# A change to a kernel

A Trainium2 kernel in raw Bass for eight cores. Each change is traced through the code before it is run; then its result is given, and at the end why.

## The inputs

From the reference program:

~~~python
kernel_name = 'mk_prb_d1_jaxref_1024_a4d800'
def setup_inputs(seed: int = 0):
    np.random.seed(seed)
    _w = jnp.asarray
    def _L0_attn_setup():
        import jax, jax.numpy as jnp
        import numpy as np
        B, S, H = (2, 8192, 1024)
        NUM_HEADS = 16
        HEAD_DIM = H // NUM_HEADS
        KERNEL = 7
        DILATION = 1
        SCALE = 1.0 / np.sqrt(HEAD_DIM)
        key = jax.random.key(seed)
        ks = jax.random.split(key, 9)
        init = 0.02
        return {'hidden_states': jax.random.normal(ks[0], (B, S, H), dtype=jnp.float32), 'w_q': jax.random.normal(ks[1], (H, H), dtype=jnp.float32) * init, 'b_q': jnp.zeros((H,), dtype=jnp.float32), 'w_k': jax.random.normal(ks[2], (H, H), dtype=jnp.float32) * init, 'b_k': jnp.zeros((H,), dtype=jnp.float32), 'w_v': jax.random.normal(ks[3], (H, H), dtype=jnp.float32) * init, 'b_v': jnp.zeros((H,), dtype=jnp.float32), 'w_o': jax.random.normal(ks[4], (H, H), dtype=jnp.float32) * init, 'b_o': jnp.zeros((H,), dtype=jnp.float32)}
    _L0_attn_in = _L0_attn_setup()
    def _L0_ffn_setup():
        import jax, jax.numpy as jnp
        import numpy as np
        EPS = 1e-05
        @jax.custom_vjp
        def ste_quantize(w):
            scale = jnp.maximum(jnp.mean(jnp.abs(w)), EPS)
            return jnp.clip(jnp.round(w / scale), -1.0, 1.0)
        def _ste_fwd(w):
            return (ste_quantize(w), None)
        def _ste_bwd(_, g):
            return (g,)
        ste_quantize.defvjp(_ste_fwd, _ste_bwd)
        key = jax.random.key(seed)
        k1, k2 = jax.random.split(key)
        x = jax.random.normal(k1, (8, 8192, 1024), dtype=jnp.float32)
        weight = jax.random.normal(k2, (1024, 1024), dtype=jnp.float32) * 0.02
        return {'x': x, 'weight': weight}
    _L0_ffn_in = _L0_ffn_setup()
    _d = {
        "L0_attn_hidden_states": _L0_attn_in["hidden_states"],
        "L0_attn_w_q": _L0_attn_in["w_q"],
        "L0_attn_b_q": _L0_attn_in["b_q"],
        "L0_attn_w_k": _L0_attn_in["w_k"],
        "L0_attn_b_k": _L0_attn_in["b_k"],
        "L0_attn_w_v": _L0_attn_in["w_v"],
        "L0_attn_b_v": _L0_attn_in["b_v"],
        "L0_attn_w_o": _L0_attn_in["w_o"],
        "L0_attn_b_o": _L0_attn_in["b_o"],
        "L0_ffn_weight": _L0_ffn_in["weight"],
    }
    _x0 = _d["L0_attn_hidden_states"]
    _d["L0_attn_hidden_states"] = jax.random.normal(jax.random.fold_in(jax.random.key(seed), 1), (2, 16384, 1024), dtype=_x0.dtype)
    del _x0
    return _d
~~~

## The kernel

This version passes the check below. Lines that stand in the diff are not repeated here, as marked.

~~~python
import contextlib
import ml_dtypes
import numpy as np
import concourse.bass as bass
import concourse.mybir as mybir
from concourse.bass_utils import run_bass_kernel_spmd
F32 = mybir.dt.float32
BF16 = mybir.dt.bfloat16
AF = mybir.ActivationFunctionType
ALU = mybir.AluOpType
AX = mybir.AxisListType
H = 1024
NH = 16
NC = 8
OWN = 4096
TQ = 122
KW = 128
# ... lines 18 to 29 stand in the diff
        self.count = {}
        self.point = {}
        self.seen = {e: {} for e in self.items}
    def do(self, eng, f, key=None):
        sem = None
        if key is not None:
            sem = eng
            self.count[sem] = self.count.get(sem, 0) + 1
            self.point[key] = (sem, self.count[sem])
        self.items[eng].append((f, sem, 1))
    def dma(self, eng, slot, f, key):
        self.count[slot] = self.count.get(slot, 0) + 16
        self.point[key] = (slot, self.count[slot])
        self.items[eng].append((f, slot, 16))
    def need(self, eng, *keys):
        for key in keys:
            sem, value = self.point[key]
            if self.seen[eng].get(sem, 0) < value:
                self.seen[eng][sem] = value
                self.items[eng].append((None, sem, value))
def build_program():
    nc = bass.Bass("TRN2", target_bir_lowering=False)
    x_h = nc.dram_tensor("x", [ROWS, H], F32, kind="ExternalInput").ap()
    w_h = {n: nc.dram_tensor(n, [H, H], F32, kind="ExternalInput").ap()
           for n in ("wq", "wk", "wv", "wo", "wft")}
    bias_h = nc.dram_tensor("bias", [128, 24], F32, kind="ExternalInput").ap()
    bo_h = nc.dram_tensor("bo", [128, H], F32, kind="ExternalInput").ap()
    id_h = nc.dram_tensor("idm", [128, 128], BF16, kind="ExternalInput").ap()
    mk_h = nc.dram_tensor("mk", [128, 3 * KW], F32, kind="ExternalInput").ap()
# ... lines 59 to 65 stand in the diff
        def sb(name, cols, dt):
            return st.enter_context(nc.sbuf_tensor(name, [128, cols], dt))
# ... lines 68 to 76 stand in the diff
        sm = [sb(f"sm{k}", 8 * KW, F32) for k in range(2)]
# ... lines 78 to 86 stand in the diff
        bias = sb("bias_sb", 24, F32)
        bq8 = sb("bq8", 8, F32)
        bvb = sb("bvb", 8 * 128, BF16)
        ones = sb("ones", 128, F32)
        cst = sb("cst", 4, F32)
        bst = [sb(f"bst{k}", 12, F32) for k in range(2)]
        mv = [sb(f"mv{k}", 4, F32) for k in range(2)]
        nmx = [sb(f"nmx{k}", 8, F32) for k in range(2)]
        den = [sb(f"den{k}", 8, F32) for k in range(2)]
        rec = [sb(f"rec{k}", 8, F32) for k in range(2)]
        wab = sb("wab", 16, F32)
        p_p, p_s, p_f = ps("p_p", 512 * NP), ps("p_s"), ps("p_f")
        p_a = ps("p_a", 512)
# ... lines 100 to 113 stand in the diff
                q.dma("gpsimd", f"{n}{half}", lambda e, k=k: e.dma_start(
                    w_b[n][:, 4 * k * H:(4 * k + 4) * H].rearrange("p (c n) -> p c n", c=4, n=H)[:, :, cols],
                    w_h[n][512 * k:512 * k + 512, cols].rearrange("(c p) n -> p c n", c=4, p=128)),
                    ("w", n, half))
        def constant_load():
            q.dma("sync", "cb", lambda e: e.dma_start(bias[:, :], bias_h[:, :]), "bias")
            q.dma("sync", "cm", lambda e: e.dma_start(mk[:, :], mk_h[:, :]), "mk")
        def consts():
            q.do("vector", lambda e: e.memset(ones[:, :], 1.0))
# ... lines 123 to 128 stand in the diff
            q.do("vector", lambda e: e.tensor_scalar_mul(bq8[:, :], bias[:, 0:8], 0.125), "bq8")
# ... lines 130 to 192 stand in the diff
            jobs[0] += 1
# ... lines 194 to 246 stand in the diff
                q.point[("v", i)] = q.point[("pj", n)]
            v_open[(i, jh)] = (n, bank)
        def v_evict(i, jh):
            n, bank = v_open.pop((i, jh))
            q.need("scalar", ("pj", n))
            if i >= 2:
                q.need("scalar", ("av", i - 2, 1))
            q.do("scalar", lambda e: e.copy(v_sb[i % 2][:, 512 * jh:512 * jh + 512], bank), ("pev", n))
# ... lines 255 to 262 stand in the diff
                for par in range(2):
# ... lines 264 to 272 stand in the diff
            return t[0:n, :].rearrange("p (h n) -> p h n", h=8, n=KW)
        def mask_max(i, hf):
            mt = 0 if i == 0 else (2 if i == NW - 1 else 1)
            q.need("vector", ("s", i, hf), "mk")
            if i >= 1:
                q.need("vector", ("en", i - 1, hf))
            q.do("vector", lambda e: e.tensor_tensor(
                heads(sm[hf]), heads(p_s),
                mk[0:TQ, KW * mt:KW * mt + KW][:, None, :].broadcast_to([TQ, 8, KW]),
                ALU.add), ("sadd", i, hf))
            q.need("vector", ("sadd", i, hf))
            if i >= 1:
                q.need("vector", ("exp", i - 1, hf))
            q.do("vector", lambda e: e.tensor_reduce(
                nmx[hf][0:TQ, :], heads(sm[hf]), AX.X, ALU.max, negate=True), ("nmx", i, hf))
        def exps(i, hf, of=range(8)):
            q.need("scalar", ("nmx", i, hf))
            if i >= 1:
                q.need("scalar", ("rec", i - 1, hf))
            for h in of:
                q.do("scalar", lambda e, h=h: e.activation(
                    sm[hf][0:TQ, KW * h:KW * h + KW], sm[hf][0:TQ, KW * h:KW * h + KW], AF.Exp,
                    bias=nmx[hf][0:TQ, h:h + 1], accum_out=den[hf][0:TQ, h:h + 1]),
                    ("exp", i, hf) if h == 7 else None)
        def weights(i, hf):
            q.need("vector", ("exp", i, hf))
            q.do("vector", lambda e: e.reciprocal(rec[hf][0:TQ, :], den[hf][0:TQ, :]), ("rec", i, hf))
            q.need("vector", ("rec", i, hf))
            if i >= 1:
                q.need("vector", ("et", i - 1, hf))
            else:
                q.need("vector", "en0")
            q.do("vector", lambda e: e.tensor_tensor(
                heads(en[hf]), heads(sm[hf]),
                rec[hf][0:TQ, :][:, :, None].broadcast_to([TQ, 8, KW]), ALU.mult), ("en", i, hf))
        def e_transpose(i, hf):
            q.need("sync", ("en", i, hf), ("av", i - 1, hf) if i >= 1 else ("ternk", 6))
            q.dma("sync", f"te{hf}", lambda e: e.dma_start_transpose(
                et[hf].rearrange("p (h n) -> p h n", h=8, n=KW), en[hf][:, :]), ("et", i, hf))
        def att_v(i, hf):
            q.need("tensor", ("et", i, hf), ("vsb", i, hf))
            if i >= 1 or hf:
                q.need("tensor", ("att", i, 0) if hf else ("att", i - 1, 1))
            for c in range(4):
                for par in range(2):
                    col, h = TQ * c, 4 * par + c
                    q.do("tensor", lambda e, c=4 * hf + c, par=par, col=col, h=h: e.matmul(
                        p_a[64 * par:64 * par + 64, col:col + TQ],
                        v_sb[i % 2][:, 128 * c + 64 * par:128 * c + 64 * par + 64],
# ... lines 322 to 377 stand in the diff
        def wf_abs(k, by):
            q.need(by, ("wf", k))
            if by == "vector":
                q.do("vector", lambda e: e.tensor_reduce(
                    wab[:, k:k + 1], wf32[k], AX.X, ALU.add, apply_absolute_value=True), ("wabs", k))
            else:
                q.do("scalar", lambda e: e.activation(
                    w_b["wft"][:, k * H:(k + 1) * H], wf32[k], AF.Abs, accum_out=wab[:, k:k + 1]),
                    ("wabs", k))
        def wf_scale():
            q.need("vector", *[("wabs", k) for k in range(8)])
            q.do("vector", lambda e: e.tensor_reduce(
                wab[:, 8:9], wab[:, 0:8], AX.X, ALU.add), "wsum")
            q.need("tensor", "wsum")
            q.do("tensor", lambda e: e.matmul(
                p_f[:, 0:1], ones[:, :], wab[:, 8:9], start=True, stop=True), "wtot")
            q.need("vector", "wtot")
            q.do("vector", lambda e: e.tensor_scalar(
                wab[:, 9:10], p_f[:, 0:1], 1.0 / (H * H), 1e-5, ALU.mult, ALU.max), "wscale")
            q.need("vector", "wscale")
# ... lines 398 to 413 stand in the diff
            q.need("tensor", ("w", "wo", jh), "bvb")
            for k in range(8):
                q.do("tensor", lambda e, k=k: e.matmul(
                    bank, bvb[:, 128 * k:128 * k + 128],
                    w_b["wo"][:, k * H + 512 * jh:k * H + 512 * jh + 512],
                    start=(k == 0), stop=(k == 7)), ("pj", n) if k == 7 else None)
            q.need("vector", ("pj", n), "bo")
            q.do("vector", lambda e: e.tensor_tensor(
                brow[:, 512 * jh:512 * jh + 512], bank, brow[:, 512 * jh:512 * jh + 512],
                ALU.add), ("pev", n))
            q.point["brow"] = q.point[("pev", n)]
# ... lines 425 to 469 stand in the diff
        weight_load("wv", 0)
# ... lines 471 to 530 stand in the diff
                    k_job(b + 1, c)
            if n < NW:
                scores(n, 0)
                mask_max(n, 0)
# ... lines 535 to 575 stand in the diff
                    e.wait_ge(sems[sem], n)
                elif sem is None:
                    f(e)
                else:
                    f(e).then_inc(sems[sem], n)
        @block.sync
        def _(e):
            run(e, q.items["sync"])
        @block.gpsimd
        def _(e):
            run(e, q.items["gpsimd"])
        @block.tensor
        def _(e):
            run(e, q.items["tensor"])
        @block.vector
        def _(e):
            run(e, q.items["vector"])
        @block.scalar
        def _(e):
            run(e, q.items["scalar"])
    return nc
def make_masks(core):
    t = np.arange(128)[:, None]
    j = np.arange(KW)[None, :]
    band = (j >= t) & (j <= t + 6)
    m = np.stack([band, band, band])
    half = NC // 2
    if core % half == 0:
        m[0][:, :3] = False
    if core % half == half - 1:
        m[2][:, OWN + 3 - TQ * (NW - 1):] = False
    add = np.where(m, np.float32(0.0), np.float32(NEG)).astype(np.float32)
    return np.ascontiguousarray(add.transpose(1, 0, 2).reshape(128, 3 * KW))
def kernel(L0_attn_hidden_states, L0_attn_w_q, L0_attn_b_q, L0_attn_w_k, L0_attn_b_k,
           L0_attn_w_v, L0_attn_b_v, L0_attn_w_o, L0_attn_b_o, L0_ffn_weight):
    x = np.ascontiguousarray(np.asarray(L0_attn_hidden_states, dtype=np.float32).reshape(-1, H))
    n_tok = x.shape[0]
    assert n_tok == NC * OWN
    xp = np.concatenate([np.zeros((3, H), np.float32), x,
                         np.zeros((ROWS - OWN - 3, H), np.float32)], axis=0)
    def vec(b):
        return np.asarray(b, np.float32).reshape(8, 128).T
    shared = {
        "wq": np.ascontiguousarray(L0_attn_w_q, dtype=np.float32),
        "wk": np.ascontiguousarray(L0_attn_w_k, dtype=np.float32),
        "wv": np.ascontiguousarray(L0_attn_w_v, dtype=np.float32),
        "wo": np.ascontiguousarray(L0_attn_w_o, dtype=np.float32),
        "wft": np.ascontiguousarray(np.asarray(L0_ffn_weight, np.float32).T),
        "bias": np.ascontiguousarray(np.concatenate(
            [vec(L0_attn_b_q), vec(L0_attn_b_k), vec(L0_attn_b_v)], axis=1)),
        "bo": np.ascontiguousarray(np.broadcast_to(
            np.asarray(L0_attn_b_o, np.float32).reshape(1, H), (128, H))),
    }
    nc = build_program()
    in_maps = []
    for c in range(NC):
        in_maps.append({**shared, "idm": np.eye(128).astype(ml_dtypes.bfloat16), "x": np.ascontiguousarray(xp[c * OWN:c * OWN + ROWS]),
                        "mk": make_masks(c)})
    res = run_bass_kernel_spmd(nc, in_maps, core_ids=list(range(NC)))
    out = np.concatenate([r["out"] for r in res.results], axis=0)
    return out.reshape(2, n_tok // 2, H).astype(np.float32)
~~~

## The check

Each version is built for the chip and then run in the instruction-level simulator with its race detector on. The run must end, and the outputs must be finite and agree with the reference within bounds. A version can fail by a data race, a semaphore race, a deadlock, NaN or inf, wrong values, a read of memory that it has not written, or a refusal by the build. The simulator fills memory that was never written with NaN and refuses most reads of bytes that still belong to an earlier tile.

## Change 1, to the kernel above

~~~diff
--- before.py
+++ after.py
@@ -18,12 +18,27 @@
 NW = 34
 BW = 4
 NB = (NW + BW - 1) // BW
-ROWS = TQ * (NW - 1) + KW + 3
+BQ = BW * TQ
+BK = BQ + KW - TQ
+NL = 33
+NO = OWN // KW
+RT = 5
+RC = RT * KW
+AR = 2 * KW
+ROWS = NL * KW
 NEG = -1.0e30
 def nwin(b):
     return min(BW, NW - BW * b)
 def own_rows(i):
     return min(TQ, OWN - TQ * i)
+def first_tile(b):
+    return BQ * b // KW
+def last_tile(b):
+    return (TQ * (BW * b + nwin(b)) + KW - TQ - 1) // KW
+def out_block(t):
+    return min(b for b in range(NB) if first_tile(b) <= t and t + 1 <= last_tile(b))
+def out_step(t):
+    return (KW * t + KW - 1) // TQ
 class Queues:
     def __init__(self):
         self.items = {e: [] for e in ("sync", "gpsimd", "tensor", "vector", "scalar")}
@@ -59,7 +74,8 @@
     out_h = nc.dram_tensor("out", [OWN, H], F32, kind="ExternalOutput").ap()
     q = Queues()
     NX, NR, NP = 3, 4, 3
-    slots = (["cm", "cb", "ci", "bo"] + [f"{n}{k}" for n in ("wq", "wk", "wv", "wo") for k in range(2)] + [f"x{k}" for k in range(NX)] + [f"r{k}" for k in range(NR)]
+    tile_of = {out_step(t): t for t in range(NO)}
+    slots = (["cm", "cb", "ci", "bo"] + [f"{n}{k}" for n in ("wq", "wk", "wv", "wo") for k in range(2)] + [f"x{k}" for k in range(5)] + [f"r{k}" for k in range(NR)]
              + [f"o{k}" for k in range(NR)] + [f"tx{k}" for k in range(2)] + [f"te{k}" for k in range(2)]
              + [f"f{k}" for k in range(8)])
     with contextlib.ExitStack() as st:
@@ -68,9 +84,9 @@
         def ps(name, cols=1024, dt=F32):
             return st.enter_context(nc.psum_tensor(name, [128, cols], dt))
         w_b = {n: sb(n + "_b", 8 * H, BF16) for n in ("wq", "wk", "wv", "wo", "wft")}
-        xnt = [sb(f"xnt{k}", 8 * BW * KW, BF16) for k in range(3)]
-        qt = [sb(f"qt{k}", 8 * BW * TQ, BF16) for k in range(2)]
-        kt = [sb(f"kt{k}", 8 * BW * KW, BF16) for k in range(2)]
+        xnt = [sb(f"xnt{k}", 8 * RC, BF16) for k in range(3)]
+        qt = [sb(f"qt{k}", 8 * BQ + 8, BF16) for k in range(2)]
+        kt = [sb(f"kt{k}", 8 * BK, BF16) for k in range(2)]
         v_sb = [sb(f"v{k}", H, BF16) for k in range(2)]
         x_sb = [sb(f"x{k}", H, F32) for k in range(NX)]
         xn = [sb(f"xn{k}", H, BF16) for k in range(2)]
@@ -78,9 +94,8 @@
         en = [sb(f"en{k}", 8 * KW, BF16) for k in range(2)]
         et2 = sb("et", 2 * H, BF16)
         et = [et2[:, H * k:H * k + H] for k in range(2)]
-        wst = sb("wst", H, F32)
         idm = sb("idm_sb", 128, BF16)
-        att = [sb(f"att{k}", 8 * TQ, BF16) for k in range(2)]
+        att = sb("att", 8 * AR, BF16)
         xr = [sb(f"xr{k}", H, F32) for k in range(NR)]
         brow = sb("brow", H, F32)
         mk = sb("mk_sb", 3 * KW, F32)
@@ -100,14 +115,13 @@
         p_t = p_a[:, :].bitcast(BF16)
         wf32 = ([xr[k][:, :] for k in range(NR)]
                 + [xnt[2][:, 2 * H * k:2 * H * k + 2 * H].bitcast(F32) for k in range(2)]
-                + [et2[:, :].bitcast(F32), wst[:, :]])
+                + [et2[:, :].bitcast(F32), att[:, :].bitcast(F32)])
         sems = {n: st.enter_context(nc.semaphore("s_" + n))
                 for n in ["sync", "gpsimd", "tensor", "vector", "scalar"] + slots}
         block = st.enter_context(nc.Block())
-        def xw(b, c, w, lo, hi):
-            return xnt[b % 3][:, w * H + c * KW + lo:w * H + c * KW + hi]
-        def block_cols(b, k):
-            return xnt[b % 3][:, :].rearrange("p (w c n) -> p w c n", w=BW, c=8, n=KW)[:, :, k, :]
+        def rows_of(b, c, row, n):
+            lo = c * RC + row - KW * first_tile(b)
+            return xnt[b % 3][:, lo:lo + n]
         def weight_load(n, half):
             cols = slice(512 * half, 512 * half + 512)
             for k in range(2):
@@ -123,6 +137,8 @@
             q.do("vector", lambda e: e.memset(cst[:, 0:1], 1e-5))
             for k in range(2):
                 q.do("vector", lambda e, k=k: e.memset(en[k][:, :], 0.0), "en0")
+            for k in range(2):
+                q.do("vector", lambda e, k=k: e.memset(qt[k][:, 8 * BQ:8 * BQ + 8], 0.0), "qt0")
             q.do("vector", lambda e: e.memset(cst[:, 1:2], -0.5), "cst")
         def bias_forms():
             q.need("vector", "bias")
@@ -130,63 +146,69 @@
             q.do("vector", lambda e: e.tensor_copy(
                 bvb[:, :].rearrange("p (c n) -> p c n", c=8, n=128),
                 bias[:, 16:24][:, :, None].broadcast_to([128, 8, 128])), "bvb")
-        def x_load(i):
-            if i >= NX:
-                q.need("sync", ("xn", i - NX))
-            q.dma("sync", f"x{i % NX}", lambda e: e.dma_start(
-                x_sb[i % NX][:, :], x_h[TQ * i:TQ * i + KW, :]), ("x", i))
-        def layer_norm(i):
-            xs, bs, m = x_sb[i % NX], bst[i % 2], mv[i % 2]
-            q.need("vector", ("x", i), "cst")
+        def x_at(r):
+            return {3: sm[0], 4: sm[1]}.get(r, x_sb[r % NX])
+        def x_load(r):
+            if r >= 5:
+                q.need("sync", ("xn", {6: 0, 7: 1}.get(r, r - NX)))
+            q.dma("sync", f"x{r % 5}", lambda e: e.dma_start(
+                x_at(r)[:, :], x_h[KW * r:KW * r + KW, :]), ("x", r))
+        def stats(r):
+            xs, bs, m = x_at(r), bst[r % 2], mv[r % 2]
+            q.need("vector", ("x", r), "cst")
             for k in range(2):
                 q.do("vector", lambda e, k=k: e.bn_stats(
-                    bs[:, 6 * k:6 * k + 6], xs[:, 512 * k:512 * k + 512]), ("bst", i, k))
-            q.need("vector", ("bst", i, 1))
-            if i >= 2:
-                q.need("vector", ("xn", i - 2))
-            q.do("vector", lambda e: e.bn_aggr(m[:, 0:2], bs[:, 0:12]), ("mv", i))
-            q.need("scalar", ("mv", i))
+                    bs[:, 6 * k:6 * k + 6], xs[:, 512 * k:512 * k + 512]), ("bst", r, k))
+            q.need("vector", ("bst", r, 1))
+            if r >= 2:
+                q.need("vector", ("xn", r - 2))
+            q.do("vector", lambda e: e.bn_aggr(m[:, 0:2], bs[:, 0:12]), ("mv", r))
+        def rstd(r):
+            m = mv[r % 2]
+            q.need("scalar", ("mv", r))
             q.do("scalar", lambda e: e.activation(
-                m[:, 2:3], m[:, 1:2], AF.Ln, bias=cst[:, 0:1]), ("ln", i))
-            q.need("scalar", ("ln", i))
+                m[:, 2:3], m[:, 1:2], AF.Ln, bias=cst[:, 0:1]), ("ln", r))
+            q.need("scalar", ("ln", r))
             q.do("scalar", lambda e: e.activation(
-                m[:, 3:4], m[:, 2:3], AF.Exp, scale=cst[:, 1:2]), ("rstd", i))
-        def normalise(i):
-            b, w = divmod(i, BW)
-            xs, m, xo = x_sb[i % NX], mv[i % 2], xn[i % 2]
-            q.need("vector", ("rstd", i))
-            if i >= 2:
-                q.need("vector", ("txn" if i < 2 * BW + 2 else "xnt", i - 2))
-            if i in (2 * BW, 2 * BW + 1):
-                q.need("vector", "wft")
+                m[:, 3:4], m[:, 2:3], AF.Exp, scale=cst[:, 1:2]), ("rstd", r))
+        def normalise(r):
+            xs, m, xo = x_at(r), mv[r % 2], xn[r % 2]
+            q.need("vector", ("rstd", r))
+            if r >= 2:
+                q.need("vector", *xn_read[r - 2])
             q.do("vector", lambda e: e.tensor_scalar(
-                xo[:, :], xs[:, :], m[:, 0:1], m[:, 3:4], ALU.subtract, ALU.mult), ("xn", i))
-        def xnt_free(eng, i):
-            if 2 * BW <= i < 3 * BW:
-                q.need(eng, ("ternk", 4 + (i - 2 * BW) // 2))
-            if i >= 3 * BW:
-                q.need(eng, ("f", i - 3 * BW), ("v", i - 3 * BW), ("qk", i // BW - 3))
-        def xnt_to(i):
-            b, w = divmod(i, BW)
-            return xnt[b % 3][:, w * H:w * H + H].rearrange("p (c n) -> p c n", c=8, n=KW)
-        def xn_by_dma(i):
-            q.need("sync", ("xn", i))
-            xnt_free("sync", i)
-            q.dma("sync", f"tx{i % 2}", lambda e: e.dma_start_transpose(xnt_to(i), xn[i % 2][:, :]),
-                  ("xnt", i))
-        def xn_by_pe(i):
-            q.need("tensor", ("xn", i), "idm")
+                xo[:, :], xs[:, :], m[:, 0:1], m[:, 3:4], ALU.subtract, ALU.mult), ("xn", r))
+        xn_read = {r: [] for r in range(NL)}
+        def region_free(eng, b):
+            if b == 2:
+                q.need(eng, ("ternk", 4), ("ternk", 5))
+            if b >= 3:
+                t = max(t for t in range(NO) if out_block(t) == b - 3)
+                q.need(eng, ("f", t), ("v", BW * (b - 3) + BW - 1), ("qk", b - 3))
+        def region_at(b, r):
+            lo = KW * (r - first_tile(b))
+            return xnt[b % 3][:, :].rearrange("p (c n) -> p c n", c=8, n=RC)[:, :, lo:lo + KW]
+        def xn_by_dma(b, r):
+            q.need("sync", ("xn", r))
+            region_free("sync", b)
+            q.dma("sync", f"tx{r % 2}", lambda e: e.dma_start_transpose(region_at(b, r), xn[r % 2][:, :]),
+                  ("xnt", b, r))
+            xn_read[r].append(("xnt", b, r))
+        t_last = []
+        def xn_by_pe(r, *blocks):
+            q.need("tensor", ("xn", r), "idm")
             if t_last:
                 q.need("tensor", t_last[-1])
             for c in range(8):
                 q.do("tensor", lambda e, c=c: e.transpose(
-                    p_t[:, KW * c:KW * c + KW], xn[i % 2][:, 128 * c:128 * c + 128], idm[:, :]),
-                    ("txn", i) if c == 7 else None)
-            q.need("scalar", ("txn", i))
-            q.do("scalar", lambda e: e.copy(
-                xnt_to(i), p_t.rearrange("p (c n) -> p c n", c=8, n=KW)), ("xnt", i))
-            t_last.append(("xnt", i))
-        t_last = []
+                    p_t[:, KW * c:KW * c + KW], xn[r % 2][:, 128 * c:128 * c + 128], idm[:, :]),
+                    ("txn", r) if c == 7 else None)
+            xn_read[r].append(("txn", r))
+            for b in blocks:
+                q.need("scalar", ("txn", r))
+                q.do("scalar", lambda e, b=b: e.copy(
+                    region_at(b, r), p_t.rearrange("p (c n) -> p c n", c=8, n=KW)), ("xnt", b, r))
+                t_last.append(("xnt", b, r))
         jobs = [0]
         def next_bank():
             n = jobs[0]
@@ -194,53 +216,55 @@
             if n >= NP:
                 q.need("tensor", ("pev", n - NP))
             return n, p_p[:, 512 * (n % NP):512 * (n % NP) + 512]
+        def tiles_of(b):
+            return range(first_tile(b), last_tile(b) + 1)
         def q_job(b, c):
             n, bank = next_bank()
-            nw = nwin(b)
-            q.need("tensor", ("w", "wq", c // 4), *[("xnt", BW * b + w) for w in range(nw)])
+            m = TQ * nwin(b)
+            q.need("tensor", ("w", "wq", c // 4), *[("xnt", b, r) for r in tiles_of(b)])
             for k in range(8):
                 q.do("tensor", lambda e, k=k: e.matmul(
-                    bank[:, 0:TQ * nw],
+                    bank[:, 0:m],
                     w_b["wq"][:, k * H + 128 * c:k * H + 128 * c + 128],
-                    block_cols(b, k)[:, 0:nw, 3:3 + TQ],
+                    rows_of(b, k, BQ * b + 3, m),
                     start=(k == 0), stop=(k == 7)), ("pj", n) if k == 7 else None)
             q.need("scalar", ("pj", n), "bq8")
             if b >= 2:
                 q.need("scalar", ("s", BW * (b - 2) + BW - 1, 1))
             q.do("scalar", lambda e: e.activation(
-                qt[b % 2][:, c * BW * TQ:c * BW * TQ + TQ * nw], bank[:, 0:TQ * nw], AF.Identity,
+                qt[b % 2][:, c * BQ:c * BQ + m], bank[:, 0:m], AF.Identity,
                 bias=bq8[:, c:c + 1], scale=0.125), ("pev", n))
             q.point[("q", b, c)] = q.point[("pev", n)]
         def k_job(b, c, by="vector"):
             n, bank = next_bank()
-            nw = nwin(b)
-            q.need("tensor", ("w", "wk", c // 4), *[("xnt", BW * b + w) for w in range(nw)])
+            m = TQ * nwin(b) + KW - TQ
+            q.need("tensor", ("w", "wk", c // 4), *[("xnt", b, r) for r in tiles_of(b)])
             for k in range(8):
                 q.do("tensor", lambda e, k=k: e.matmul(
-                    bank[:, 0:KW * nw],
+                    bank[:, 0:m],
                     w_b["wk"][:, k * H + 128 * c:k * H + 128 * c + 128],
-                    block_cols(b, k)[:, 0:nw, :],
+                    rows_of(b, k, BQ * b, m),
                     start=(k == 0), stop=(k == 7)), ("pj", n) if k == 7 else None)
             q.point[("qk", b)] = q.point[("pj", n)]
             q.need(by, ("pj", n), "bias")
             if b >= 2:
                 q.need(by, ("s", BW * (b - 2) + BW - 1, 1))
-            to = kt[b % 2][:, c * BW * KW:c * BW * KW + KW * nw]
+            to = kt[b % 2][:, c * BK:c * BK + m]
             if by == "vector":
                 q.do("vector", lambda e: e.tensor_scalar(
-                    to, bank[:, 0:KW * nw], bias[:, 8 + c:9 + c], None, ALU.add), ("pev", n))
+                    to, bank[:, 0:m], bias[:, 8 + c:9 + c], None, ALU.add), ("pev", n))
             else:
                 q.do("scalar", lambda e: e.activation(
-                    to, bank[:, 0:KW * nw], AF.Identity, bias=bias[:, 8 + c:9 + c]), ("pev", n))
+                    to, bank[:, 0:m], AF.Identity, bias=bias[:, 8 + c:9 + c]), ("pev", n))
             q.point[("k", b, c)] = q.point[("pev", n)]
         v_open = {}
         def v_job(i, jh):
             b, w = divmod(i, BW)
             n, bank = next_bank()
-            q.need("tensor", ("w", "wv", jh), ("xnt", i))
+            q.need("tensor", ("w", "wv", jh), *[("xnt", b, r) for r in tiles_of(b)])
             for k in range(8):
                 q.do("tensor", lambda e, k=k: e.matmul(
-                    bank, xw(b, k, w, 0, KW),
+                    bank, rows_of(b, k, TQ * i, KW),
                     w_b["wv"][:, k * H + 512 * jh:k * H + 512 * jh + 512],
                     start=(k == 0), stop=(k == 7)), ("pj", n) if k == 7 else None)
             if jh == 1:
@@ -255,8 +279,9 @@
             q.point[("vsb", i, jh)] = q.point[("pev", n)]
         def scores(i, hf):
             b, w = divmod(i, BW)
+            q.need("tensor", "qt0")
             for c in range(4 * hf, 4 * hf + 4):
-                q.need("tensor", ("q", b, c), ("k", b, c))
+                q.need("tensor", ("q", b, min(c + 1, 7)), ("k", b, c))
             if i >= 1 or hf:
                 q.need("tensor", ("sadd", i, 0) if hf else ("sadd", i - 1, 1))
             for c in range(4 * hf, 4 * hf + 4):
@@ -264,9 +289,9 @@
                     col = 512 * par + KW * (c % 4)
                     rows = slice(64 * par, 64 * par + 64)
                     q.do("tensor", lambda e, c=c, col=col, rows=rows: e.matmul(
-                        p_s[0:TQ, col:col + KW],
-                        qt[b % 2][rows, c * BW * TQ + w * TQ:c * BW * TQ + w * TQ + TQ],
-                        kt[b % 2][rows, c * BW * KW + w * KW:c * BW * KW + w * KW + KW],
+                        p_s[:, col:col + KW],
+                        qt[b % 2][rows, c * BQ + w * TQ:c * BQ + w * TQ + KW],
+                        kt[b % 2][rows, c * BK + w * TQ:c * BK + w * TQ + KW],
                         start=True, stop=True),
                         ("s", i, hf) if (c % 4 == 3 and par == 1) else None)
         def heads(t, n=TQ):
@@ -322,56 +347,60 @@
                         et[hf][:, KW * h:KW * h + TQ],
                         start=True, stop=True), ("av", i, hf) if (c == 3 and par == 1) else None)
         def att_evict(i, hf):
+            n = own_rows(i)
             q.need("scalar", ("av", i, hf))
-            if i >= 2:
-                q.need("scalar", ("o", i - 2))
-            q.do("scalar", lambda e: e.copy(
-                att[i % 2][:, 4 * TQ * hf:4 * TQ * hf + 4 * TQ], p_a[:, 0:4 * TQ]), ("att", i, hf))
-        def f_proj(i):
-            b, w = divmod(i, BW)
-            q.need("tensor", "wft")
-            if i >= 1:
-                q.need("tensor", ("out", i - 1))
+            if i == 0:
+                q.need("scalar", ("ternk", 7))
+            if TQ * i + n > AR:
+                q.need("scalar", ("o", (TQ * i + n - 1 - AR) // KW))
+            done = 0
+            while done < n:
+                at = (TQ * i + done) % AR
+                m = min(n - done, AR - at)
+                q.do("scalar", lambda e, done=done, at=at, m=m: e.copy(
+                    att[:, :].rearrange("p (c n) -> p c n", c=8, n=AR)[:, 4 * hf:4 * hf + 4, at:at + m],
+                    p_a[:, 0:4 * TQ].rearrange("p (c n) -> p c n", c=4, n=TQ)[:, :, done:done + m]),
+                    ("att", i, hf))
+                done += m
+        def f_proj(t):
+            b = out_block(t)
+            q.need("tensor", "wft", *[("xnt", b, r) for r in (t, t + 1)])
+            if t >= 1:
+                q.need("tensor", ("out", t - 1))
             for k in range(8):
                 for jh in range(2):
                     q.do("tensor", lambda e, k=k, jh=jh: e.matmul(
-                        p_f[0:TQ, 512 * jh:512 * jh + 512], xw(b, k, w, 3, 3 + TQ),
+                        p_f[:, 512 * jh:512 * jh + 512], rows_of(b, k, KW * t + 3, KW),
                         w_b["wft"][:, k * H + 512 * jh:k * H + 512 * jh + 512],
-                        start=(k == 0), stop=False), ("f", i) if (k == 7 and jh == 1) else None)
-        def o_proj(i):
+                        start=(k == 0), stop=False), ("f", t) if (k == 7 and jh == 1) else None)
+        def o_proj(t):
+            i = out_step(t)
             q.need("tensor", ("w", "wo", 0), ("w", "wo", 1), ("att", i, 0))
             for k in range(8):
                 if k == 4:
                     q.need("tensor", ("att", i, 1))
+                lo = k * AR + KW * t % AR
                 for jh in range(2):
-                    q.do("tensor", lambda e, k=k, jh=jh: e.matmul(
-                        p_f[0:TQ, 512 * jh:512 * jh + 512], att[i % 2][:, k * TQ:k * TQ + TQ],
+                    q.do("tensor", lambda e, k=k, jh=jh, lo=lo: e.matmul(
+                        p_f[:, 512 * jh:512 * jh + 512], att[:, lo:lo + KW],
                         w_b["wo"][:, k * H + 512 * jh:k * H + 512 * jh + 512],
-                        start=False, stop=(k == 7)), ("o", i) if (k == 7 and jh == 1) else None)
-        def xr_load(i):
-            if i >= NR:
-                q.need("sync", ("st", i - NR))
-            else:
-                q.need("sync", ("ternk", i))
-            q.dma("sync", f"r{i % NR}", lambda e: e.dma_start(
-                xr[i % NR][:, :], x_h[3 + TQ * i:3 + TQ * i + KW, :]), ("xr", i))
-        def xr_bias(i):
-            n = own_rows(i)
-            q.need("gpsimd", ("xr", i), "brow")
+                        start=False, stop=(k == 7)), ("o", t) if (k == 7 and jh == 1) else None)
+        def xr_load(t):
+            q.need("sync", ("st", t - NR) if t >= NR else ("ternk", t))
+            q.dma("sync", f"r{t % NR}", lambda e: e.dma_start(
+                xr[t % NR][:, :], x_h[3 + KW * t:3 + KW * t + KW, :]), ("xr", t))
+        def xr_bias(t):
+            q.need("gpsimd", ("xr", t), "brow")
             q.do("gpsimd", lambda e: e.tensor_tensor(
-                xr[i % NR][0:n, :], xr[i % NR][0:n, :], brow[0:n, :], ALU.add), ("xrb", i))
-        def out_add(i):
-            n = own_rows(i)
-            q.need("vector", ("o", i), ("xrb", i))
+                xr[t % NR][:, :], xr[t % NR][:, :], brow[:, :], ALU.add), ("xrb", t))
+        def out_add(t):
+            q.need("vector", ("o", t), ("xrb", t))
             q.do("vector", lambda e: e.tensor_tensor(
-                xr[i % NR][0:n, :], p_f[0:n, :], xr[i % NR][0:n, :], ALU.add), ("out", i))
-        def store(i):
-            n = own_rows(i)
-            q.need("sync", ("out", i))
-            m = n // 16 * 16
-            for lo, hi in ((0, m), (m, n)):
-                q.dma("sync", f"o{i % NR}", lambda e, lo=lo, hi=hi: e.dma_start(
-                    out_h[TQ * i + lo:TQ * i + hi, :], xr[i % NR][lo:hi, :]), ("st", i))
+                xr[t % NR][:, :], p_f[:, :], xr[t % NR][:, :], ALU.add), ("out", t))
+        def store(t):
+            q.need("sync", ("out", t))
+            q.dma("sync", f"o{t % NR}", lambda e: e.dma_start(
+                out_h[KW * t:KW * t + KW, :], xr[t % NR][:, :]), ("st", t))
         def wf_load(k):
             q.dma("sync", f"f{k}", lambda e: e.dma_start(
                 wf32[k], w_h["wft"][128 * k:128 * k + 128, :]), ("wf", k))
@@ -398,16 +427,17 @@
             q.do("vector", lambda e: e.tensor_scalar_mul(wab[:, 10:11], wab[:, 9:10], 0.5))
             q.do("vector", lambda e: e.tensor_scalar_mul(wab[:, 11:12], wab[:, 9:10], -0.5), "wthr")
         def wf_tern(j, k):
-            up, dn = w_b["wft"][:, k * H:(k + 1) * H], xn[j % 2]
-            q.need("vector", "wthr", ("txn", 2 * BW - 1))
+            up = w_b["wft"][:, k * H:(k + 1) * H]
+            dn = brow[:, 512 * (j % 2):512 * (j % 2) + 512].bitcast(BF16)
+            q.need("vector", "wthr")
             if j >= 2:
                 q.need("vector", ("tern", j - 2))
             q.do("vector", lambda e: e.tensor_scalar(
                 up, wf32[k], wab[:, 10:11], wab[:, 9:10], ALU.is_gt, ALU.mult))
             q.do("vector", lambda e: e.tensor_scalar(
-                dn[:, :], wf32[k], wab[:, 11:12], wab[:, 9:10], ALU.is_lt, ALU.mult), ("wdn", k))
+                dn, wf32[k], wab[:, 11:12], wab[:, 9:10], ALU.is_lt, ALU.mult), ("wdn", k))
             q.need("vector", ("wdn", k))
-            q.do("vector", lambda e: e.tensor_tensor(up, up, dn[:, :], ALU.subtract), ("tern", j))
+            q.do("vector", lambda e: e.tensor_tensor(up, up, dn, ALU.subtract), ("tern", j))
             q.point["wft"] = q.point[("ternk", k)] = q.point[("tern", j)]
         def bias_half(jh):
             n, bank = next_bank()
@@ -425,45 +455,42 @@
         def bias_row():
             bias_half(0)
             bias_half(1)
-        AHEAD = 2 * BW
-        def block_load(i):
-            if i < NW:
-                x_load(i)
         x_load(0)
         q.dma("sync", "ci", lambda e: e.dma_start(idm[:, :], id_h[:, :]), "idm")
-        x_load(1)
+        for r in (1, 2, 3):
+            x_load(r)
         constant_load()
-        x_load(2)
-        q.need("gpsimd", ("x", 1))
+        q.need("gpsimd", ("x", 2))
         weight_load("wq", 0)
         weight_load("wq", 1)
+        q.need("sync", ("w", "wq", 0))
+        x_load(4)
+        consts()
+        stats(0)
+        rstd(0)
+        for r in range(1, 4):
+            stats(r)
+            normalise(r - 1)
+            rstd(r)
+            xn_by_pe(r - 1, 0)
+        bias_forms()
+        normalise(3)
+        for r in (5, 6, 7):
+            x_load(r)
+        q.need("gpsimd", ("x", 6))
         weight_load("wk", 0)
         weight_load("wk", 1)
-        consts()
-        layer_norm(0)
-        layer_norm(1)
-        normalise(0)
-        x_load(3)
-        xn_by_pe(0)
-        layer_norm(2)
-        normalise(1)
-        xn_by_pe(1)
-        layer_norm(3)
-        normalise(2)
-        xn_by_pe(2)
-        bias_forms()
-        normalise(3)
-        xn_by_pe(3)
-        q.need("sync", ("w", "wq", 1))
-        x_load(4)
+        xn_by_pe(3, 0, 1)
+        for c in range(6):
+            q_job(0, c)
+        for r in range(4, 8):
+            stats(r)
+            rstd(r)
+            normalise(r)
+            xn_by_pe(r, 1)
+            if r in (5, 6):
+                q_job(0, r + 1)
         q.need("sync", ("w", "wk", 0))
-        x_load(5)
-        x_load(6)
-        for c in range(8):
-            q_job(0, c)
-        layer_norm(4)
-        normalise(4)
-        x_load(7)
         for k in range(8):
             wf_load(k)
         q.need("gpsimd", ("wf", 5))
@@ -471,60 +498,71 @@
         weight_load("wv", 1)
         weight_load("wo", 0)
         weight_load("wo", 1)
-        q.dma("sync", "bo", lambda e: e.dma_start(brow[:, :], bo_h[:, :]), "bo")
+        for r in range(8, 8 + NX):
+            x_load(r)
+        for c in range(8):
+            q_job(1, c)
         for c in range(8):
             k_job(0, c)
-            if c % 2 == 1:
-                xn_by_pe(4 + c // 2)
-                if c < 7:
-                    layer_norm(5 + c // 2)
-                    normalise(5 + c // 2)
-        for i in range(2 * BW, 2 * BW + NX):
-            x_load(i)
+            wf_abs(c, "scalar")
         scores(0, 0)
         mask_max(0, 0)
         scores(0, 1)
         mask_max(0, 1)
+        wf_scale()
+        terns = list(enumerate((6, 7, 4, 5, 0, 1, 2, 3)))
         for c in range(8):
-            q_job(1, c)
+            k_job(1, c, "scalar")
             if c >= 1:
                 exps(0, (c - 1) // 4, range(2 * ((c - 1) % 4), 2 * ((c - 1) % 4) + 2))
-            if c in (5, 6, 7):
-                wf_abs({5: 1, 6: 4, 7: 6}[c], "scalar")
+            if c == 4:
+                for j, k in terns[:2]:
+                    wf_tern(j, k)
+                weights(0, 0)
         exps(0, 1, range(6, 8))
-        wf_abs(0, "vector")
-        wf_abs(2, "vector")
-        weights(0, 0)
-        for k in (3, 5, 7):
-            wf_abs(k, "vector")
+        for j, k in terns[2:4]:
+            wf_tern(j, k)
         weights(0, 1)
-        k_job(1, 0, "scalar")
-        k_job(1, 1, "scalar")
-        wf_scale()
-        for j, k in enumerate((6, 4, 5, 0, 1, 2, 3, 7)):
-            wf_tern(j, k)
-        for c in range(2, 8):
-            k_job(1, c, "scalar")
         v_job(0, 0)
         v_evict(0, 0)
         v_job(0, 1)
         v_evict(0, 1)
         e_transpose(0, 0)
         e_transpose(0, 1)
-        xr_load(0)
-        xr_load(1)
+        def stats_of_step(s):
+            b = 2 + s // BW
+            r = first_tile(b) + 1 + s % BW if b < NB else NL
+            return r if b < NB and r <= last_tile(b) else None
+        def late_terns():
+            for j, k in terns[4:]:
+                wf_tern(j, k)
+            q.need("sync", "wft")
+            q.dma("sync", "bo", lambda e: e.dma_start(brow[:, :], bo_h[:, :]), "bo")
+            xr_load(0)
+            xr_load(1)
         for s in range(NW):
             b, w = divmod(s, BW)
             n = s + 1
-            ahead = [i for i in ((AHEAD, AHEAD + 1) if s == 0 else (s + AHEAD + 1,)) if i < NW]
+            t, before = tile_of.get(s), tile_of.get(s - 1)
+            r, after = stats_of_step(s), stats_of_step(s + 1)
             qk = b >= 1 and b + 1 < NB
-            if s + 2 < NW:
-                xr_load(s + 2)
-            if s >= 1:
-                if n < NW:
-                    xr_bias(n)
-                out_add(s - 1)
-                store(s - 1)
+            if before is not None:
+                out_add(before)
+                store(before)
+            if s == 0:
+                stats(r)
+                rstd(r)
+            if r is not None:
+                normalise(r)
+                if w == 0:
+                    xn_by_dma(b + 2, r - 1)
+                xn_by_dma(b + 2, r)
+                if r + NX < NL:
+                    x_load(r + NX)
+            if t is not None and t + 2 < NO:
+                xr_load(t + 2)
+            if t is not None and t >= 1:
+                xr_bias(t)
             if qk:
                 for c in (2 * w, 2 * w + 1):
                     q_job(b + 1, c)
@@ -535,41 +573,42 @@
                 v_job(n, 0)
                 v_evict(n, 0)
                 exps(n, 0)
-            for i in ahead:
-                layer_norm(i)
-            if n < NW:
                 v_job(n, 1)
                 v_evict(n, 1)
                 scores(n, 1)
                 mask_max(n, 1)
-            for i in ahead:
-                normalise(i)
-                xn_by_dma(i)
-                block_load(i + NX)
+            if after is not None:
+                stats(after)
             if n < NW:
                 weights(n, 0)
+            if s == 0:
+                late_terns()
             att_v(s, 0)
             att_evict(s, 0)
             if n < NW:
                 e_transpose(n, 0)
-            f_proj(s)
-            if s == 0:
-                bias_row()
-                xr_bias(0)
-                xr_bias(1)
+            if t is not None:
+                f_proj(t)
             if n < NW:
                 exps(n, 1, range(4))
             att_v(s, 1)
             att_evict(s, 1)
             if n < NW:
                 exps(n, 1, range(4, 8))
+            if after is not None:
+                rstd(after)
+            if n < NW:
                 weights(n, 1)
                 e_transpose(n, 1)
-            o_proj(s)
-        out_add(NW - 1)
-        store(NW - 1)
-        for i in range(NW - NR, NW):
-            q.need("sync", ("st", i))
+            if t == 0:
+                bias_row()
+                xr_bias(0)
+            if t is not None:
+                o_proj(t)
+        out_add(NO - 1)
+        store(NO - 1)
+        for t in range(NO - NR, NO):
+            q.need("sync", ("st", t))
         def run(e, items):
             for f, sem, n in items:
                 if f is None:
~~~

### Trace

1. Hunks in order.
- Constants: BQ=488, BK=494, RC=640, AR=256, ROWS=4224, plus tile and step functions.
- `slots` gets x0..x4; `tx0`, `tx1` stay.
- Buffers: `xnt` 5120 columns, `qt` 3912, `kt` 3952, one ring `att` of 2048; `wst` is gone and `wf32[7]` lies in `att`.
- `rows_of`, `region_at`, the `qt0` memset, x loads partly into `sm`, `stats`/`rstd` split, `region_free`, `xn_read`.
- q/k/v jobs read contiguous rows; scores write 128 partitions.
- `f_proj`, `o_proj`, xr, out and store work by 128-row tiles.
- `wf_tern` uses `brow` as scratch; prologue and step loop are reordered.

2. Geometry. `first_tile` gives 0,3,7,11,15,19,22,26,30 and `last_tile` 3,7,11,15,19,22,26,30,32. No block has more than 5 tiles, which fits RC. Neighbouring blocks share a tile. The worst k operand is b=6: 2928-2816=112, +494=606, below 640. The last v window, i=33, gives 186+128=314, inside 3 loaded tiles. Host rows: 28672+4224=32896=3+32768+125. In bounds.

3. Space, in bytes per partition: weights 81920, xnt 30720, qt 15648, kt 15808, v 4096, x 12288, xn 4096, sm 8192, en 4096, et 4096, idm 256, att 4096, xr 16384, brow 4096, mk 1536, small ones about 3088. The sum is 210416, against about 208 KiB. It fits. PSUM is 3+2+2+1 = 8 banks.

4. Are the score operands written? For w=3 the stationary operand spans columns 366..493 of chunk c, so 6 come from chunk c+1. `min(c + 1, 7)` waits for that one, and c=7 reads the zeroed tail after `"qt0"`. For b=8, w=1, columns 244..249 hold block 6's finite values. Rows 122..127 of `p_s` are not read by `heads`. No fault.

5. x buffers. x3 and x4 lie in `sm[0]`, `sm[1]`; x5 goes to `x_sb[2]` after xn2, x6 to `x_sb[0]` after xn0, x7 to `x_sb[1]` after xn1, x8 after xn5. `mask_max(0,0)` overwrites `sm[0]` after waiting for scores, which depend on transposed tile 3, hence on xn3. Semaphore x{r%5}: x5 shares x0's, and sync has waited for xn2 by then. x11 shares x6's and waits for xn8. Each earlier load has been consumed.

6. Attention ring. Step i=2 ends at column 366: (365-256)//128=0, so it waits for ("o",0), issued in step 1. In general the needed tile's out_step is at most (122i-8)//122 = i-1, so the key exists and the wait can be met. At i=33, n=70 ends at 4096. `o_proj(31)` reads 3968..4095, all evicted by step 33. `(KW*t) % AR` parses as intended. i=0 waits for ("ternk",7), which frees `wf32[7]`.

7. Scratch in `brow`. Each half holds 1024 bf16 values; reuse waits for ("tern", j-2). The `bo` load follows `q.need("sync", "wft")`, the last ternary. `bias_row` runs in step 1, before `xr_bias(0)`. `xnt[2]` waits for ternk 4 and 5, `et` for ternk 6. These close.

8. Output steps. out_step gives 1,2,3,... and skips 21 (t=19 at 20, t=20 at 22). `out_add(19)` comes in step 21, before `f_proj(20)`. `xr_load(t+2)` waits for ("st", t-2), issued earlier. No key is missing.

9. Region reuse. Block 3 starts at s=4 and waits for ("f",2), issued at s=3, plus ("v",3) and ("qk",0). Block 6, s=16, waits for f14, issued at s=15. Block 8, s=24, waits for f21, issued at s=23. The data hazards on the three regions are covered.

10. Semaphores of the transposes: `q.dma("sync", f"tx{r % 2}", ...)`. Before the change, transpose i waited for xn(i), which waited for transpose i-2, so the previous user of the slot had completed. Does this still hold now that one tile is transposed twice? In step 0 the order is (2,7) on tx1, then (2,8) on tx0. Step 1: (2,9) on tx1 after xn9, and `normalise(9)` waits for `xn_read[7]`, which includes (2,7). Step 2 puts (2,10) on tx0. Step 3 puts (2,11) on tx1 after xn11, which waits for (2,9). Those are ordered; tx1 then stands to reach 48.

11. Step 4 has w=0 and r=12. The first call is `xn_by_dma(b + 2, r - 1)`, that is (3,11), again on tx1, raising it to 64. Its waits are ("xn",11), already seen, and `region_free`: f2, v3, qk0. Does any of these imply that (2,11) landed? ("xnt",2,11) sits in `xn_read[11]`, awaited only by `normalise(13)` in step 5, and in `tiles_of(2)`, awaited by tensor in `q_job(2,0)`, emitted in step 4 with nothing holding sync until that wait. The sync waits left from steps 3 and 4 are en(4,*), av(3,*), out(1), out(2) and store slots. The tensor work behind them uses block 0 and 1 tiles, v and et; f2 needs (0,2) and (0,3). None waits for tx1 >= 48.

12. So (2,11) and (3,11) can be in flight together on tx1 while tensor waits for tx1 >= 48 to read tile 11 in region 2. The Trainium skill's DMA page says a DMA's increment is collected from engines that finish independently, that one queue does not complete in order, and that two in-flight DMAs sharing one semaphore can let the earlier wait pass too soon. The wait at 48 is therefore one that increments of (3,11) can help to meet.

13. Is this a pattern the other slots share? Weight halves put two DMAs on one semaphore but wait only for the total. `te{hf}` is separated by av(i-1,hf), x by xn, r by st. Only tx has an intermediate wait with a later increment unordered. It recurs: (3,15) at s=7 and (4,15) at s=8, with `q_job(3,0)` in step 8 waiting for (3,15). Block 5's tile 22 is transposed twice too, at s=14 and again at s=16.

14. Remaining places. p_t and p_a share a bank: tensor has waited for ("xnt",1,7) in q_job(1) before `att_v(0,0)`. Transpose destinations start at multiples of 256 bytes within the tile, and all transposes go from sync, so one stream. mv reuse is ordered by xn(r-2), bst reuse by vector's wait for ("bst", r-1, 1).

15. Weighing. Values, space, bounds and liveness come out sound. The one fault is the shared tx slot when a boundary tile is transposed for two blocks, first met at step 4. It is an ordering fault on the semaphore, independent of actual timing, so a race detector should report it before any wrong value. The remaining doubt is whether the detector treats same-queue transposes as completing in order. The forecast is a semaphore race.

Verdict before the run: it fails with a semaphore race (chance of passing: 20 in 100).

### Result

The version failed with a semaphore race.

~~~text
SemaphoreRace: SP (I-128) increments semaphore 131:s_tx1 from 48 to 64 and is not ordered after PE (I-1313)'s wait for it >= 48, which can be met by SP (I-116) (incremented it to 48) and also by this update: on hardware the wait may pass after either.
~~~

## Trying a fix

Steps 11 and 12 found it: I-116 is transpose (2,11), I-128 is (3,11), and I-1313 is the tensor wait for s_tx1 >= 48. A repair must make sync wait for a tile's first transpose before its second. Inside `xn_by_dma` this covers every shared tile.

~~~diff
--- before.py
+++ after.py
@@ -190,5 +190,5 @@
             return xnt[b % 3][:, :].rearrange("p (c n) -> p c n", c=8, n=RC)[:, :, lo:lo + KW]
         def xn_by_dma(b, r):
-            q.need("sync", ("xn", r))
+            q.need("sync", ("xn", r), *xn_read[r])
             region_free("sync", b)
             q.dma("sync", f"tx{r % 2}", lambda e: e.dma_start_transpose(region_at(b, r), xn[r % 2][:, :]),
~~~

The increment to 64 now follows all those up to 48, so the wait for 48 is sound. Tiles 15, 19, 22, 26 and 30 get the same wait; other slot uses already follow through `xn_read[r - 2]`. The first use of each tile sees an empty list, tile 7 only `("txn", 7)`. Sync waits only for work issued earlier, so no deadlock cycle appears, and no space is added. The remaining risk is a second fault that this race hid. Chance of passing: 85 in 100.

The patched version passed the check.

The run confirms that ordering the second transpose behind the first clears the race, and no second fault showed; the patched version was not run on a chip. The patch cures the fault and gives up the overlap of a tile's two DMA transposes, with sync held meanwhile. "this covers every shared tile" is too wide: tile 3 goes only through `xn_by_pe` and needs no such wait. Tile 7's added `("txn", 7)` orders no two DMAs. "A repair must make sync wait" is too strong as well: a semaphore of its own for the second transpose, or an order behind tensor's wait for 48, would also remove this race.

## Why change 1 failed

The Trainium skill's DMA page gives the rule: when two DMAs in flight share a semaphore, a wait meant for the first can pass on the second's increments. A chip could be harmed: the matmul could read tile 11 of region 2 before it has fully landed.

In the passing kernel each window was transposed once. ("xn", i) followed ("xnt", i-2), the slot's previous user.

The trace in hindsight. The forecast of the trace was right. Steps 10 to 12 decided it, and they hold. The doubt in step 15, whether the detector takes same-queue transposes as completing in order, is settled: it does not. The repeat (3,15) with (4,15), named in step 13, was not reported, since the run names one pair; the patched version makes sync wait for the first transpose of tile 15, and of tile 22, before the second. The pass agrees with the space, bounds and liveness steps in the simulator.

To carry over. When a change adds a DMA to a semaphore slot, for instance by transferring one tile twice, look for every wait for an intermediate count of that slot. Each later increment that can help to meet that wait must be ordered after it, or after the increments that the wait counts; it races when it is ordered after neither.
